# A change to a kernel

A Trainium2 kernel in raw Bass. Each change is traced through the code before it is run; then its result is given, and at the end why.

## The inputs

From the reference program:

~~~python
kernel_name = 'mk_xattn_ffn_d1_seqx_r8_220e33'
~~~

The reference program's inputs, by name, type and shape:

~~~text
x: float32 [8, 256, 256]
ctx_2048: float32 [8, 64, 256]
L0_xattn_Wq: float32 [256, 256]
L0_xattn_bq: float32 [256]
L0_xattn_Wkv: float32 [256, 512]
L0_xattn_bkv: float32 [512]
L0_xattn_Wp: float32 [256, 256]
L0_xattn_bp: float32 [256]
L0_ffn_router_w: float32 [8, 256]
L0_ffn_wg: float32 [8, 256, 256]
L0_ffn_wu: float32 [8, 256, 256]
L0_ffn_wd: float32 [8, 256, 256]
~~~

## The kernel

This version passes the check below. Parts that the changes do not touch are left out, as marked.

~~~python
import concourse.bass as bass
from concourse import mybir
from contextlib import ExitStack
import math
class Signal:
    def __init__(self, sem, per_tile):
        self.sem, self.per_tile = sem, per_tile
    def value(self, tile, nth):
        register, offset = tile
        fixed = self.per_tile * offset + nth
        return fixed if register is None else register * self.per_tile + fixed
def cross_attention_moe(nc, x, ctx_t, wq, wkv, wp, biases, router, w_experts, out):
    fp32, bf16, fp16 = mybir.dt.float32, mybir.dt.bfloat16, mybir.dt.float16
# ... lines 14 to 17 left out
    P = 128
    TOKENS, D = x.shape
    KEYS = ctx_t.shape[1]
    EXPERTS = router.shape[2]
    HEADS = 16
    HD = D // HEADS
    DC = D // P
    KC = KEYS // P
    TILES = TOKENS // P
    PAIRS = HEADS // 2
    PARTS = 3
    BIAS_ROWS = 65
    SLOT = 64
    ROWS = PARTS * HD
    RING = 4
# ... lines 33 to 37 left out
    MAGIC = 1.5 * 2.0 ** 23
    LEVELS = 255.0
    OFFSET = 1024.0
    LN_EPS = 1e-5
    Q_EPS = 1e-5
# ... lines 43 to 46 left out
    with ctx:
        def sb(name, shape, dt):
            return ctx.enter_context(nc.sbuf_tensor(name, shape, dt))
        def pb(name, shape, dt):
            return ctx.enter_context(nc.psum_tensor(name, shape, dt))
        def sem(name):
            return ctx.enter_context(nc.semaphore(name))
        def signal(name, per_tile=1):
            return Signal(sem(name), per_tile)
# ... lines 56 to 64 left out
        bias3 = sb("bias3", [P, 4 * D], bf16)
        ones_b = sb("ones_b", [P, KEYS], bf16)
# ... lines 67 to 75 left out
        tab_t = sb("tab_t", [P, EXPERTS], fp32)
        ident = sb("ident", [P, P], fp32)
# ... lines 78 to 88 stand in the diff
        V = sb("V", [P, KC, D], fp16)
        k_max = sb("k_max", [P, KC, HEADS], fp32)
        k_step = sb("k_step", [P, KC, HEADS], fp32)
        k_inv = sb("k_inv", [P, KC, HEADS], fp32)
        k_s = sb("k_s", [P, KC, D], fp32)
        k_i = sb("k_i", [P, KC, D], fp32)
        k_q = sb("k_q", [P, KC, D], fp32)
        k_r1 = sb("k_r1", [P, KC, D], fp32)
        k_rep = sb("k_rep", [P, KC, HEADS, SLOT], bf16)
# ... lines 98 to 101 left out
        v_i = sb("v_i", [P, DC, KEYS], fp16)
        x_ln = sb("x_ln", [P, 2, D], fp32)
        x_res = sb("x_res", [P, 2, D], fp32)
        bn1 = sb("bn1", [P, 6], fp32)
# ... lines 106 to 111 stand in the diff
        q_step = sb("q_step", [P, HEADS], fp32)
# ... lines 113 to 124 stand in the diff
        z = sb("z", [P, 2, HEADS], fp32)
        rz = sb("rz", [P, HEADS], fp32)
# ... lines 127 to 149 left out
        h_scale = sb("h_scale", [P, 2, 1], fp32)
# ... lines 151 to 155 left out
        h_max = sb("h_max", [P, 1], fp32)
        h_abs = sb("h_abs", [P, 1], fp32)
        h_inv = sb("h_inv", [P, 1], fp32)
        h_mul = sb("h_mul", [P, 1], fp32)
# ... lines 160 to 166 left out
        heads_out = pb("heads_out", [P, 2 * D], fp32)
        front = pb("front", [P, 2 * D], fp32)
        back = pb("back", [P, 2 * D], fp32)
        ffn = pb("ffn", [P, 2 * D], fp32)
        front_b = front[:, :].bitcast(bf16).rearrange("p (n q) -> p n q", q=P)
# ... lines 172 to 176 left out
        got_wp = sem("got_wp")
        got_router = sem("got_router")
        got_experts = [sem(f"got_experts{e}") for e in range(EXPERTS)]
        zero_ready = sem("zero_ready")
        probs_set = sem("probs_set")
        idents_ready = sem("idents_ready")
        ones_ready = sem("ones_ready")
        kv_bias_cleared = sem("kv_bias_cleared")
        qp_bias_cleared = sem("qp_bias_cleared")
        qp_bias_rest = sem("qp_bias_rest")
# ... lines 187 to 194 left out
        kT_ready = sem("kT_ready")
        v_psum = sem("v_psum")
# ... lines 197 to 202 stand in the diff
        w_abs_ready_dve = sem("w_abs_ready_dve")
        w_sum_psum = sem("w_sum_psum")
# ... lines 205 to 212 left out
        y_out = [sem(f"y_out{i}") for i in range(2)]
        bn1_done = signal("bn1_done")
# ... lines 215 to 220 stand in the diff
        q_psum = signal("q_psum")
# ... lines 222 to 234 stand in the diff
        rz_done = signal("rz_done")
        attn_done = signal("attn_done")
# ... lines 237 to 256 left out
        h_scale_done = signal("h_scale_done")
# ... lines 258 to 265 left out
        h_chain = signal("h_chain", 4)
        y_scale_done = signal("y_scale_done")
# ... lines 268 to 274 left out
        KV, QP = slice(0, 2 * D), slice(2 * D, 4 * D)
        key_banks = [a[:, :].bitcast(bf16).rearrange("p (n q) -> p n q", q=P) for a in (back, ffn, heads_out, back)]
        def shift(tile, by):
            return tile[0], tile[1] + by
        def number(tile):
            return tile[1] if tile[0] is None else None
        def exists(tile):
            return tile[0] is not None or 0 <= tile[1] < TILES
        def unit(tile, pair):
            return shift(tile, pair // PAIRS), pair % PAIRS
        def after(eng, what, tile, nth=None):
            if not exists(tile):
                return
            eng.wait_ge(what.sem, what.value(tile, what.per_tile if nth is None else nth))
        def parity(tile):
            return tile[1] % 2
# ... lines 291 to 300 left out
        def carry(eng, name):
            eng.sem_inc(reached[name], 1)
        THIRD_LAST, NEXT_LAST, LAST = (None, TILES - 3), (None, TILES - 2), (None, TILES - 1)
# ... lines 304 to 315 left out
        def by_head(a):
            return a.rearrange("p (h d) -> p h d", d=HD)
        @block.sync
        def _(sp):
            def rows(v, t):
                return v[t[1]] if t[0] is None else v[t[0] + t[1]]
            def load(into, done, t):
                sp.dma_start(into[:, parity(t), :], rows(x_v, t)).then_inc(done[parity(t)], 16)
            sp.dma_start(bias_row[:, :], biases.broadcast_to([BIAS_ROWS, 4 * D])).then_inc(got_bias, 16)
# ... lines 325 to 331 left out
            for c in range(DC):
                sp.wait_ge(v_int_ready, c + 1)
                sp.dma_start_transpose(V[:, :, c * P:(c + 1) * P], v_i[:, c, :]).then_inc(V_ready, 16)
# ... lines 335 to 338 left out
            def turn_probs(t, pair):
# ... lines 340 to 342 left out
                sp.dma_start_transpose(probsT[:, pair % RING, :, :],
                                       probs[:, pair % RING, :, :].rearrange("p a k -> p (a k)")) \
                    .then_inc(probsT_done[pair % RING].sem, 16)
            def store(t):
                sp_after(y_done, t)
                sp.dma_start(rows(out_v, t), y[:, parity(t), :]).then_inc(y_out[parity(t)], 16)
# ... lines 349 to 356 left out
            def tile_work(t):
                ahead, ahead2 = shift(t, 1), shift(t, 2)
                back1, ffn1, ffn2 = shift(t, -1), shift(t, -2), shift(t, -3)
# ... lines 360 to 389 left out
        def _(act):
# ... lines 391 to 419 left out
            def mask_out(t):
                after(act, hm_done, shift(t, -2))
                from_psum(maskT_psum, maskT_done, t, maskT[:, parity(t), :, :], mask_bank(t))
            def gate_out(t):
                from_psum(gu_psum, relu_done, t, g_relu[:, :], gate_bank(t)[:, 0:D], ACT.Relu)
                after(act, relu_done, t)
                after(act, h_done, shift(t, -1))
                nc.scalar.activation(g_square[:, :], g_relu[:, :], ACT.Square).then_inc(square_done.sem, 1)
            def exps(t, pair):
# ... lines 429 to 435 stand in the diff
                    after(act, rz_done, shift(t, -2))
                i, s = pair % 2, pair % RING
                low = probs[:, s, :, :].rearrange("p a b -> p (a b)").bitcast(u8) \
# ... lines 439 to 444 stand in the diff
            def weights_ternary(n):
                for i in range(n + 1, n + W_EACH, 2):
# ... lines 447 to 449 left out
            act.wait_ge(qp_bias_cleared, 1)
            act.wait_ge(got_bias, 16)
            nc.scalar.activation(bias_hi[:, QP], bias_row[:, QP], ACT.Copy).then_inc(qp_bias_chain, 1)
            act.wait_ge(qp_bias_chain, 1)
            nc.scalar.activation(bias3[0:1, QP], bias_hi[0:1, QP], ACT.Copy).then_inc(qp_bias_ready, 1)
            weights_abs(0)
            act.wait_ge(qp_bias_rest, 1)
            nc.scalar.activation(bias_mid[:, QP], bias_r1[:, QP], ACT.Copy).then_inc(qp_bias_chain, 1)
            act.wait_ge(qp_bias_chain, 2)
            nc.scalar.activation(bias3[32:33, QP], bias_mid[32:33, QP], ACT.Copy).then_inc(qp_bias_ready, 1)
            weights_abs(1)
            act.wait_ge(qp_bias_rest, 2)
            nc.scalar.activation(bias3[64:65, QP], bias_row[64:65, QP], ACT.Copy).then_inc(qp_bias_ready, 1)
# ... lines 463 to 471 left out
            act.wait_ge(probs_set, RING // 2)
            exps((None, 0), 0)
            first_norm_out((None, 1))
            def tile_work(t):
                ahead, ahead2 = shift(t, 1), shift(t, 2)
                back1, ffn1, ffn2 = shift(t, -1), shift(t, -2), shift(t, -3)
                for u in range(PAIRS):
# ... lines 479 to 495 left out
                    if u == 7:
                        if exists(ahead2):
                            first_norm_out(ahead2)
            run(act, tile_work)
            attention_out(LAST)
            mask_out(NEXT_LAST)
            second_norm_out(LAST)
            gate_out(NEXT_LAST)
            mask_out(LAST)
            gate_out(LAST)
            after(act, hm_done, NEXT_LAST)
            act.wait_ge(last_hT_psum, 1)
# ... lines 508 to 519 stand in the diff
                after(pool, v_done, t)
                nc.gpsimd.tensor_tensor(r[:, :], var[:, :], minus_half[:, :], ALU.pow).then_inc(done.sem, 1)
            def rounded(t, x, x_ready, nth, inverse, m, m_done, q, q_read, q_done):
                after(pool, x_ready, t, nth)
                carry(pool, "pool")
                nc.gpsimd.tensor_scalar(m[:, :], x[:, :], inverse[:, :], MAGIC, ALU.mult, ALU.add) \
                    .then_inc(m_done.sem, 1)
                after(pool, m_done, t)
                after(pool, q_read, shift(t, -1))
                carry(pool, "pool")
# ... lines 530 to 535 stand in the diff
                t, pair = unit(t, pair)
                if not exists(t):
                    return
                i = pair % 2
                after(pool, max_done, t, pair + 1)
                if pair == 0:
# ... lines 542 to 553 stand in the diff
                for i, scaled in enumerate((q_nscale, q_scale)):
# ... lines 555 to 563 stand in the diff
            pool.wait_ge(qp_bias_chain, 2)
            pool.wait_ge(qp_bias_rest, 1)
            nc.gpsimd.tensor_tensor(bias_row[:, QP], bias_r1[:, QP], bias_mid[:, QP], ALU.subtract) \
                .then_inc(qp_bias_rest, 1)
            for i in range(2):
                nc.gpsimd.memset(y[:, i, :], 0.0).then_inc(y_out[i], 16)
# ... lines 570 to 575 stand in the diff
                after(pool, a_chain, t, 2)
                nc.gpsimd.tensor_tensor(c1[:, :], a_step[:, :], a_step[:, :], ALU.mult).then_inc(c_chain.sem, 1)
            def hidden_scale(t):
                after(pool, sel_done, t)
                nc.gpsimd.tensor_tensor(c2[:, :], a_step[:, :], sel[:, parity(t), 0:1], ALU.mult) \
                    .then_inc(c_chain.sem, 1)
# ... lines 582 to 587 stand in the diff
                after(pool, y_done, shift(t, -1))
                nc.gpsimd.tensor_tensor(y_scale[:, :], h_abs[:, :], sel[:, parity(t), 1:2], ALU.mult) \
                    .then_inc(y_scale_done.sem, 1)
            def weights_scaled(n):
                m, e = n % 3, n // 3
                pool.wait_ge(w_step_ready, 2)
                nc.gpsimd.tensor_scalar(raw(n), raw(n), w_inv[:, m, e:e + 1], MAGIC, ALU.mult, ALU.add) \
                    .then_inc(w_scaled, 1)
            def tile_work(t):
                ahead, ahead2 = shift(t, 1), shift(t, 2)
                back1, ffn1, ffn2 = shift(t, -1), shift(t, -2), shift(t, -3)
                for u in range(PAIRS):
                    bias(t, u + 2)
                    if t[0] is None and 0 <= 8 * t[1] + u - W_FROM < 3 * EXPERTS // W_EACH:
                        for n in range(W_EACH):
# ... lines 603 to 608 stand in the diff
                            result_scale(ffn2)
                    if u == 2:
                        if exists(ahead):
                            q_scales(ahead)
                    if u == 4:
                        if exists(ahead2):
                            first_rstd(ahead2)
                        if exists(ffn1):
# ... lines 617 to 647 stand in the diff
            dve.wait_ge(kv_bias_cleared, 1)
# ... lines 649 to 651 left out
            nc.vector.tensor_copy(bias3[0:1, KV], bias_hi[0:1, KV]).then_inc(kv_bias_ready, 1)
            nc.vector.tensor_tensor(bias_r1[:, KV], bias_row[:, KV], bias_hi[:, KV], ALU.subtract) \
# ... lines 654 to 657 left out
            nc.vector.tensor_copy(bias3[32:33, KV], bias_mid[32:33, KV]).then_inc(kv_bias_ready, 1)
            nc.vector.tensor_tensor(bias_row[:, KV], bias_r1[:, KV], bias_mid[:, KV], ALU.subtract) \
                .then_inc(kv_bias_chain, 1)
            dve.wait_ge(kv_bias_chain, 4)
            nc.vector.tensor_copy(bias3[64:65, KV], bias_row[64:65, KV]).then_inc(kv_bias_ready, 1)
            def first_stats(t):
                arrived(dve, x_ln_in, t)
# ... lines 665 to 677 stand in the diff
                                        op=ALU.max, apply_absolute_value=True).then_inc(q_chain.sem, 1)
                after(dve, q_chain, t, 1)
                after(dve, q_scale_done, shift(t, -1))
                nc.vector.tensor_scalar(q_step[:, :], q_max[:, :], 1.0 / 127.0, S_EPS * math.sqrt(HD),
                                        ALU.mult, ALU.max).then_inc(q_chain.sem, 1)
# ... lines 683 to 685 left out
            def query_scaled(t):
                after(dve, q_chain, t, 3)
                nc.vector.tensor_tensor(by_head(q_s[:, :]), by_head(front[:, 0:D]),
                                        q_inv[:, :].unsqueeze(2).broadcast_to([P, HEADS, HD]),
# ... lines 690 to 704 stand in the diff
                    return
                after(dve, scores_done, t, pair + 1)
                nc.vector.tensor_reduce(s_max[:, pair % 2, :], scores[pair % 2][:, :, :], axis=AX.X, op=ALU.max) \
# ... lines 708 to 711 left out
            nc.vector.memset(minus_off[:, :], -OFFSET)
            for e in range(EXPERTS):
# ... lines 714 to 720 stand in the diff
                return slice(i * KC // 2, (i + 1) * KC // 2)
            def heads_of(a, i):
                return a[:, half(i), :].rearrange("p k (h d) -> p (k h) d", d=HD)
            def flat(a, i):
                return a[:, half(i), :].rearrange("p k h -> p (k h)")
            def spread(a, i):
                return flat(a, i).unsqueeze(2).broadcast_to([P, KC // 2 * HEADS, HD])
            def part(j, i):
                return k_rep[:, half(i), :, j * HD:(j + 1) * HD].rearrange("p k h d -> p (k h) d")
            def key_max(i):
                dve.wait_ge(k_psum, (i + 1) * KC // 2)
# ... lines 732 to 744 left out
            def key_rounded(i):
                dve.wait_ge(k_chain[i], 4)
                nc.vector.tensor_scalar(k_i[:, half(i), :], k_s[:, half(i), :], MAGIC, MAGIC,
                                        ALU.add, ALU.subtract).then_inc(k_chain[i], 1)
# ... lines 749 to 766 left out
            def key_part_2(i):
                dve.wait_ge(k_chain[i], 10)
                if i == 0:
                    dve.wait_ge(ones_ready, 2)
# ... lines 771 to 793 left out
            key_rest_1(1)
# ... lines 795 to 802 stand in the diff
                                        apply_absolute_value=True).then_inc(v_chain, 1)
            dve.wait_ge(v_chain, DC)
            nc.vector.tensor_scalar(v_step[:, :], v_max[:, :], 1.0 / 127.0, S_EPS, ALU.mult, ALU.max) \
# ... lines 806 to 809 left out
            for c in range(DC):
                nc.vector.tensor_scalar(v_s[:, c, :], scores[1][:, c, :], v_inv[:, c:c + 1], MAGIC,
                                        ALU.mult, ALU.add).then_inc(v_chain, 1)
# ... lines 813 to 818 left out
            def output_rows():
                dve.wait_ge(got_wp, 16)
                for c in range(DC):
                    nc.vector.tensor_scalar(wp_sb[:, c, :], wp_raw[:, c, :], v_step[:, c:c + 1], 0.0,
                                            ALU.mult, ALU.add).then_inc(wp_ready, 1)
# ... lines 824 to 830 left out
            def weight_steps():
                dve.wait_ge(w_sum_psum, 1)
                nc.vector.tensor_scalar(w_step[:, :, :].rearrange("p m e -> p (m e)"), ffn[:, 0:3 * EXPERTS],
                                        1.0 / (D * D), Q_EPS, ALU.mult, ALU.max).then_inc(w_step_ready, 1)
                dve.wait_ge(w_step_ready, 1)
                nc.vector.reciprocal(w_inv[:, :, :], w_step[:, :, :]).then_inc(w_step_ready, 1)
                nc.vector.tensor_tensor(tab_t[:, :], w_step[:, 0, :], w_step[:, 0, :], ALU.mult).then_inc(w_chain, 1)
# ... lines 838 to 840 left out
                nc.vector.tensor_tensor(tab[:, 0, :], tab_t[:, :], w_step[:, 1, :], ALU.mult).then_inc(w_chain, 1)
            def weights_ternary(n):
# ... lines 843 to 846 left out
                for i in range(n, n + W_EACH, 2):
                    dve.wait_ge(w_clipped, i // 2 + 1)
                    nc.vector.tensor_scalar(made(i), made(i), -1.0, 1.0, ALU.max, ALU.mult).then_inc(w_ready, 1)
            def sums_inverse(t):
                after(dve, exp_done, t)
                after(dve, attn_done, shift(t, -1))
                nc.vector.reciprocal(rz[:, :], z[:, parity(t), :]).then_inc(rz_done.sem, 1)
# ... lines 854 to 874 left out
            def second_norm(t):
                after(dve, rstd2_done, t)
                after(dve, lnT2_psum, shift(t, -1))
                nc.vector.tensor_scalar(ln2[:, :], x2[:, x2_slot(t), :], mv2[:, 0:1], rstd2[:, :],
                                        ALU.subtract, ALU.mult).then_inc(ln2_done.sem, 1)
# ... lines 880 to 883 left out
            def input_step(t):
                after(dve, a_chain, t, 1)
                after(dve, h_scale_done, shift(t, -1))
                nc.vector.tensor_scalar(a_step[:, :], a_max[:, :], 1.0 / 127.0, Q_EPS / 127.0,
                                        ALU.mult, ALU.max).then_inc(a_chain.sem, 1)
# ... lines 889 to 908 left out
            def expert_steps(t):
                after(dve, mask_done, t)
                nc.vector.tensor_tensor(sel_t[:, :, :], mask[:, :].unsqueeze(1).broadcast_to([P, 2, EXPERTS]),
                                        tab[:, :, :], ALU.mult).then_inc(sel_chain.sem, 1)
# ... lines 913 to 916 left out
            def by_expert(t, c, to, src, src_done, done, free):
                if c == 0:
                    after(dve, maskT_done, t)
                    after(dve, src_done, t)
                    after(dve, free, shift(t, -1))
                nc.vector.tensor_tensor(to[:, c, :, :], maskT[:, parity(t), :, :],
                                        src[:, c, :].unsqueeze(1).broadcast_to([P, EXPERTS, P]),
                                        ALU.mult).then_inc(done.sem, 1)
            def hidden(t):
                after(dve, square_done, t)
                after(dve, h_m_done, shift(t, -1))
                nc.vector.tensor_tensor(h[:, :], g_square[:, :], gate_bank(t)[:, D:2 * D], ALU.mult) \
                    .then_inc(h_done.sem, 1)
            def hidden_max(t):
# ... lines 931 to 949 stand in the diff
                arrived(dve, y_out, t)
                p = parity(t)
                nc.vector.scalar_tensor_tensor(out=y[:, p, :], in0=ffn[:, 0:D], scalar=y_scale[:, :],
                                               in1=x2[:, x2_slot(t), :], op0=ALU.mult, op1=ALU.add) \
                    .then_inc(y_done.sem, 1)
            def tile_work(t):
                ahead, ahead2 = shift(t, 1), shift(t, 2)
                back1, ffn1, ffn2 = shift(t, -1), shift(t, -2), shift(t, -3)
                for u in range(PAIRS):
                    maxima(t, u + 2)
                    if number(t) == 0 and u + 1 < len(ABS_COUNTS):
# ... lines 961 to 963 left out
                    if u == 0:
                        if exists(ffn2):
# ... lines 966 to 973 stand in the diff
                        if exists(ffn1):
                            by_expert(ffn1, 0, am, aT, aT_done, am_done, gu_psum)
                        if exists(back1):
                            sums_inverse(back1)
                        if exists(ahead):
                            query_steps(ahead)
                        if exists(back1):
                            heads_normalised(back1)
                    if u == 2:
                        if exists(ffn2):
                            by_expert(ffn2, 0, hm, hT, hT_done, hm_done, y_psum)
                        if exists(ahead):
                            query_inverse(ahead)
                            query_scaled(ahead)
                            query_rounded(ahead)
                    if u == 3:
                        if exists(ahead2):
# ... lines 991 to 998 stand in the diff
                        if exists(back1):
                            residual(back1)
                        if exists(ahead2):
                            first_aggregate(ahead2)
                        if exists(back1):
                            second_stats(back1)
                        if exists(ffn1):
                            by_expert(ffn1, 1, am, aT, aT_done, am_done, gu_psum)
                        if exists(back1):
                            second_aggregate(back1)
# ... lines 1009 to 1016 stand in the diff
                            input_step(back1)
                            input_inverse(back1)
                    if u == 7:
                        if exists(back1):
                            logit_max(back1)
                        if exists(ffn1):
                            hidden(ffn1)
                        if exists(back1):
                            logit_rank(back1)
                        if exists(ffn1):
                            hidden_max(ffn1)
# ... lines 1028 to 1035 stand in the diff
                        weight_steps()
                    if t[0] is None and 0 <= 8 * t[1] + u - W_FROM - 1 < 3 * EXPERTS // W_EACH:
                        weights_ternary(W_EACH * (8 * t[1] + u - W_FROM - 1))
# ... lines 1039 to 1045 stand in the diff
            by_expert(NEXT_LAST, 0, am, aT, aT_done, am_done, gu_psum)
            by_expert(THIRD_LAST, 0, hm, hT, hT_done, hm_done, y_psum)
# ... lines 1048 to 1050 left out
            by_expert(THIRD_LAST, 1, hm, hT, hT_done, hm_done, y_psum)
# ... lines 1052 to 1055 left out
            by_expert(NEXT_LAST, 1, am, aT, aT_done, am_done, gu_psum)
            result(THIRD_LAST)
# ... lines 1058 to 1060 left out
            expert_mask(LAST)
            expert_steps(LAST)
# ... lines 1063 to 1080 stand in the diff
            result(LAST)
        @block.tensor
        def _(pe):
            def add_bias(to, which):
                nc.tensor.matmul(to, ones_b[:, 0:P], bias3[:, which * D:(which + 1) * D], start=True, stop=False)
            def product(to, lhs, rhs, biased=False):
                for c in range(DC):
                    last = nc.tensor.matmul(to, lhs(c), rhs(c), start=(c == 0 and not biased), stop=(c == DC - 1))
                return last
            def turn_norm(t, bank, ln, done, psum):
                after(pe, done, t)
                for c in range(DC):
                    last = nc.tensor.transpose(bank[:, c * P:(c + 1) * P], ln[:, c * P:(c + 1) * P], ident[:, :])
                last.then_inc(psum.sem, 1)
            def queries(t, c):
                if c == 0:
                    after(pe, lnT1_done, t)
                    add_bias(front[:, 0:D], 2)
                ins = nc.tensor.matmul(front[:, 0:D], lnT1[:, c, :], wq_sb[:, c, :], start=False, stop=(c == DC - 1))
# ... lines 1100 to 1109 stand in the diff
                t, pair = unit(t, pair)
                if not exists(t):
                    return
                if pair == 0:
                    after(pe, qT_done, t)
                before, b_pair = unit(t, pair - 2)
                for j in range(2):
                    after(pe, exp_done, before, 2 * b_pair + j + 1)
                    r = slice(j * SLOT, j * SLOT + ROWS)
                    last = nc.tensor.matmul(scores[pair % 2][:, j, :], qT[r, parity(t), pair, :],
                                            kT[r, pair, :], start=True, stop=True)
                last.then_inc(scores_done.sem, 1)
            def values(t, pair):
                t, pair = unit(t, pair)
                if not exists(t):
                    return
# ... lines 1126 to 1134 stand in the diff
                    for k in range(KC):
                        last = nc.tensor.matmul(heads_out[:, hd * HD:(hd + 1) * HD],
                                                probsT[:, pair % RING, j * KC + k, :],
                                                V[:, k, hd * HD:(hd + 1) * HD], start=False,
                                                stop=(hd == HEADS - 1 and k == KC - 1))
                last.then_inc(pv_done.sem, 1)
            pe.wait_ge(ones_ready, 1)
            pe.wait_ge(kv_bias_ready, 3)
            pe.wait_ge(got_kv, 32)
            for k in range(KC):
# ... lines 1145 to 1159 left out
            for k in range(KC):
# ... lines 1161 to 1163 left out
                for p in range(PAIRS):
                    last = nc.tensor.transpose(key_banks[k][:, p, :],
                                               k_rep[:, k, 2 * p:2 * p + 2, :].rearrange("p h s -> p (h s)"),
                                               ident_b[:, :])
                last.then_inc(kT_psum, 1)
# ... lines 1169 to 1171 left out
            pe.wait_ge(kT_ready, KC)
# ... lines 1173 to 1178 left out
            def gate_up(t, part):
# ... lines 1180 to 1188 left out
                for i in range(part * each, (part + 1) * each):
                    c, e = i // EXPERTS, i % EXPERTS
                    last = nc.tensor.matmul(gate_bank(t), am[:, c, e, :],
                                            gu_w[:, c, e, :, :].rearrange("p a n -> p (a n)"),
                                            start=(i == 0), stop=(i == DC * EXPERTS - 1))
                if part == FFN_PARTS - 1:
                    last.then_inc(gu_psum.sem, 1)
# ... lines 1196 to 1208 left out
            def spread_mask(t):
                after(pe, mask_done, t)
                for e in range(EXPERTS):
                    last = nc.tensor.transpose(mask_bank(t)[:, e, :], mask[:, e:e + 1].broadcast_to([P, P]),
                                               ident_b[:, :])
                last.then_inc(maskT_psum.sem, 1)
            def down(t, part):
# ... lines 1216 to 1223 left out
                for i in range(part * each, (part + 1) * each):
                    c, e = i // EXPERTS, i % EXPERTS
                    last = nc.tensor.matmul(ffn[:, 0:D], hm[:, c, e, :], dn_w[:, c, e, :],
                                            start=(i == 0), stop=(i == DC * EXPERTS - 1))
                if part == FFN_PARTS - 1:
                    last.then_inc(y_psum.sem, 1)
# ... lines 1230 to 1238 left out
            def tile_work(t):
                ahead, ahead2 = shift(t, 1), shift(t, 2)
                back1, ffn1, ffn2 = shift(t, -1), shift(t, -2), shift(t, -3)
# ... lines 1242 to 1312 left out
            for c in range(DC):
                last = nc.tensor.transpose(front_b[:, c, :], h_q[:, c * P:(c + 1) * P], ident_b[:, :])
            last.then_inc(last_hT_psum, 1)
# ... lines 1316 to 1322 left out
    batch, tokens, dim = a["x"].shape
# ... lines 1324 to 1347 left out
~~~

## The check

Each version is built for the chip and then run in the instruction-level simulator with its race detector on. The run must end, and the outputs must be finite and agree with the reference within bounds. A version can fail by a data race, a semaphore race, a deadlock, NaN or inf, wrong values, a read of memory that it has not written, or a refusal by the build. The simulator fills memory that was never written with NaN and refuses most reads of bytes that still belong to an earlier tile.

## Change 1, to the kernel above

~~~diff
--- before.py
+++ after.py
@@ -78,11 +78,13 @@
         ident_b = sb("ident_b", [P, P], bf16)
         ones = sb("ones", [P, P], fp32)
         minus_off = sb("minus_off", [P, P], fp16)
+        V_half = sb("V_half", [P, KC // 2, D], fp16)
+        V_sum = sb("V_sum", [P, D], fp16)
         minus_half = sb("minus_half", [P, 1], fp32)
+        minus_one = sb("minus_one", [P, 1], fp32)
         eps = sb("eps", [P, 1], fp32)
         minus_magic = sb("minus_magic", [P, 1], fp32)
         first_exp = sb("first_exp", [P, 1], fp32)
-        ln_levels = sb("ln_levels", [P, 2], fp32)
         head_scale = sb("head_scale", [P, 2, HEADS], fp32)
         order = sb("order", [P, EXPERTS], fp32)
         kT = sb("kT", [P, PAIRS, KEYS], bf16)
@@ -106,6 +108,7 @@
         mv1 = sb("mv1", [P, 2], fp32)
         var1 = sb("var1", [P, 1], fp32)
         rstd1 = sb("rstd1", [P, 1], fp32)
+        mean1 = sb("mean1", [P, 1], fp32)
         ln1 = sb("ln1", [P, D], fp32)
         lnT1 = sb("lnT1", [P, DC, P], fp32)
         q_max = sb("q_max", [P, HEADS], fp32)
@@ -113,12 +116,10 @@
         q_inv = sb("q_inv", [P, HEADS], fp32)
         q_s = sb("q_s", [P, D], fp32)
         q_i = sb("q_i", [P, D], bf16)
-        q_rep = sb("q_rep", [P, HEADS, SLOT // HD, HD], bf16)
         q_scale = sb("q_scale", [P, 2, HEADS], fp32)
         q_nscale = sb("q_nscale", [P, 2, HEADS], fp32)
         qT = sb("qT", [P, 2, PAIRS, P], bf16)
         s_max = sb("s_max", [P, 2, 2], fp32)
-        nb0 = sb("nb0", [P, 2, 2], fp32)
         nb = sb("nb", [P, 2, 2], fp32)
         probs = sb("probs", [P, RING, 2, KEYS], fp16)
         probsT = sb("probsT", [P, RING, 2 * KC, P], fp16)
@@ -197,6 +198,8 @@
         v_chain = sem("v_chain")
         v_int_ready = sem("v_int_ready")
         V_ready = sem("V_ready")
+        V_half_ready = sem("V_half_ready")
+        V_sum_ready = sem("V_sum_ready")
         wp_ready = sem("wp_ready")
         reached = {e: sem(f"reached_{e}") for e in ("sp", "pool", "dve")}
         w_abs_ready = sem("w_abs_ready")
@@ -215,6 +218,7 @@
         mv1_done = signal("mv1_done")
         var1_done = signal("var1_done")
         rstd1_done = signal("rstd1_done")
+        mean1_done = signal("mean1_done")
         ln1_done = signal("ln1_done")
         lnT1_psum = signal("lnT1_psum")
         lnT1_done = signal("lnT1_done")
@@ -222,13 +226,11 @@
         q_chain = signal("q_chain", 4)
         q_scale_done = signal("q_scale_done", 2)
         q_i_done = signal("q_i_done")
-        q_rep_done = signal("q_rep_done")
         qT_psum = signal("qT_psum")
         qT_done = signal("qT_done")
         scores_done = signal("scores_done", PAIRS)
         max_done = signal("max_done", PAIRS)
-        nb0_done = signal("nb0_done", PAIRS)
-        nb_done = signal("nb_done", PAIRS)
+        nb_done = signal("nb_done", HEADS)
         exp_done = signal("exp_done", HEADS)
         probsT_done = [signal(f"probsT_done{i}", 16 * PAIRS // RING) for i in range(RING)]
         pv_done = signal("pv_done", PAIRS)
@@ -429,7 +431,6 @@
                 t, pair = unit(t, pair)
                 if not exists(t):
                     return
-                after(act, nb_done, t, pair + 1)
                 before, b_pair = unit(t, pair - RING)
                 after(act, probsT_done[b_pair % RING], before, 16 * (b_pair // RING + 1))
                 if pair == 0:
@@ -439,6 +440,7 @@
                     .rearrange("p (a b two) -> p a b two", a=2, two=2)
                 for j in range(2):
                     hd = 2 * pair + j
+                    after(act, nb_done, t, hd + 1)
                     nc.scalar.activation(low[:, j, :, 0], scores[i][:, j, :], ACT.Exp,
                                          bias=nb[:, i, j:j + 1], scale=q_scale[:, parity(t), hd:hd + 1],
                                          accum_out=z[:, parity(t), hd:hd + 1]).then_inc(exp_done.sem, 1)
@@ -508,12 +510,14 @@
             nc.scalar.activation(hT[:, :, :], front_b[:, 0:DC, :], ACT.Copy).then_inc(hT_done.sem, 16)
         @block.gpsimd
         def _(pool):
+            nc.gpsimd.memset(ones_b[:, :], 1.0).then_inc(ones_ready, 1)
+            nc.gpsimd.memset(bias3[:, QP].bitcast(fp32), 0.0).then_inc(qp_bias_cleared, 1)
             pool.wait_ge(zero_ready, 1)
             nc.gpsimd.affine_select(out=ident[:, :], in_=ident[:, :], compare_op=ALU.not_equal, fill=1.0,
                                     base=0, pattern=[[-1, P]], channel_multiplier=1).then_inc(idents_ready, 1)
-            nc.gpsimd.memset(bias3[:, QP].bitcast(fp32), 0.0).then_inc(qp_bias_cleared, 1)
-            nc.gpsimd.memset(ones_b[:, :], 1.0).then_inc(ones_ready, 1)
             nc.gpsimd.memset(k_rep[:, :, :, ROWS:SLOT].rearrange("p k h s -> p (k h) s"), 0.0).then_inc(ones_ready, 1)
+            for i in range(RING // 2):
+                nc.gpsimd.memset(probs[:, 2 * i:2 * i + 2, :, :], OFFSET).then_inc(probs_set, 1)
             def rstd(t, mv, mv_done, var, v_done, r, done):
                 after(pool, mv_done, t)
                 nc.gpsimd.tensor_tensor(var[:, :], mv[:, 1:2], eps[:, :], ALU.add).then_inc(v_done.sem, 1)
@@ -530,6 +534,13 @@
                 nc.gpsimd.tensor_scalar(q[:, :], m[:, :], -MAGIC, 1.0, ALU.add, ALU.mult).then_inc(q_done.sem, 1)
             def first_rstd(t):
                 rstd(t, mv1, mv1_done, var1, var1_done, rstd1, rstd1_done)
+                nc.gpsimd.tensor_tensor(mean1[:, :], mv1[:, 0:1], minus_one[:, :], ALU.mult).then_inc(mean1_done.sem, 1)
+            def first_norm(t):
+                after(pool, rstd1_done, t)
+                after(pool, mean1_done, t)
+                after(pool, lnT1_psum, shift(t, -1))
+                nc.gpsimd.tensor_scalar(ln1[:, :], x_ln[:, parity(t), :], mean1[:, :], rstd1[:, :],
+                                        ALU.add, ALU.mult).then_inc(ln1_done.sem, 1)
             def second_rstd(t):
                 rstd(t, mv2, mv2_done, var2, var2_done, rstd2, rstd2_done)
             def bias(t, pair):
@@ -542,12 +553,10 @@
                     after(pool, q_scale_done, t)
                 before, b_pair = unit(t, pair - 2)
                 after(pool, exp_done, before, 2 * b_pair + 2)
-                nc.gpsimd.tensor_tensor(nb0[:, i, :], s_max[:, i, :],
-                                        q_nscale[:, parity(t), 2 * pair:2 * pair + 2], ALU.mult) \
-                    .then_inc(nb0_done.sem, 1)
-                after(pool, nb0_done, t, pair + 1)
-                nc.gpsimd.tensor_tensor(nb[:, i, :], nb0[:, i, :], ln_levels[:, :], ALU.add) \
-                    .then_inc(nb_done.sem, 1)
+                for j in range(2):
+                    hd = 2 * pair + j
+                    nc.gpsimd.tensor_scalar(nb[:, i, j:j + 1], s_max[:, i, j:j + 1], q_nscale[:, parity(t), hd:hd + 1],
+                                            math.log(LEVELS), ALU.mult, ALU.add).then_inc(nb_done.sem, 1)
             def q_scales(t):
                 after(pool, q_chain, t, 2)
                 after(pool, exp_done, shift(t, -2))
@@ -555,9 +564,9 @@
                     nc.gpsimd.tensor_tensor(scaled[:, parity(t), :], q_step[:, :], head_scale[:, i, :],
                                             ALU.mult).then_inc(q_scale_done.sem, 1)
             first_rstd((None, 0))
-            for i in range(RING // 2):
-                nc.gpsimd.memset(probs[:, 2 * i:2 * i + 2, :, :], OFFSET).then_inc(probs_set, 1)
+            first_norm((None, 0))
             first_rstd((None, 1))
+            first_norm((None, 1))
             pool.wait_ge(qp_bias_chain, 1)
             nc.gpsimd.tensor_tensor(bias_r1[:, QP], bias_row[:, QP], bias_hi[:, QP], ALU.subtract) \
                 .then_inc(qp_bias_rest, 1)
@@ -570,6 +579,11 @@
             q_scales((None, 0))
             bias((None, 0), 0)
             bias((None, 0), 1)
+            pool.wait_ge(V_ready, 16 * DC)
+            nc.gpsimd.tensor_tensor(V_half[:, :, :], V[:, 0:KC // 2, :], V[:, KC // 2:KC, :], ALU.add) \
+                .then_inc(V_half_ready, 1)
+            pool.wait_ge(V_half_ready, 1)
+            nc.gpsimd.tensor_tensor(V_sum[:, :], V_half[:, 0, :], V_half[:, 1, :], ALU.add).then_inc(V_sum_ready, 1)
             def input_rounded(t):
                 rounded(t, ln2, a_chain, 3, a_inv, a_m, a_m_done, a_q, aT_done, a_q_done)
             def input_square(t):
@@ -582,6 +596,15 @@
                 after(pool, c_chain, t)
                 nc.gpsimd.tensor_tensor(h_scale[:, parity(t), :], c1[:, :], c2[:, :], ALU.mult) \
                     .then_inc(h_scale_done.sem, 1)
+            def hidden_abs(t):
+                after(pool, h_chain, t, 1)
+                after(pool, h_scale_done, t)
+                nc.gpsimd.tensor_scalar(h_abs[:, :], h_max[:, :], h_scale[:, parity(t), :], Q_EPS,
+                                        ALU.mult, ALU.max).then_inc(h_chain.sem, 1)
+            def hidden_factor(t):
+                after(pool, h_chain, t, 3)
+                nc.gpsimd.tensor_scalar(h_mul[:, :], h_inv[:, :], h_scale[:, parity(t), :], 127.0,
+                                        ALU.mult, ALU.mult).then_inc(h_chain.sem, 1)
             def hidden_rounded(t):
                 rounded(t, h, h_chain, 4, h_mul, h_m, h_m_done, h_q, hT_done, h_q_done)
             def result_scale(t):
@@ -603,6 +626,7 @@
                             weights_scaled(W_EACH * (8 * t[1] + u - W_FROM) + n)
                     if u == 0:
                         if exists(ffn2):
+                            hidden_factor(ffn2)
                             hidden_rounded(ffn2)
                     if u == 1:
                         if exists(ffn2):
@@ -617,31 +641,41 @@
                             hidden_scale(ffn1)
                         if exists(back1):
                             second_rstd(back1)
+                    if u == 5:
+                        if exists(ahead2):
+                            first_norm(ahead2)
                     if u == 6:
                         if exists(back1):
                             input_rounded(back1)
                     if u == 7:
                         if exists(back1):
                             input_square(back1)
+                        if exists(ffn1):
+                            hidden_abs(ffn1)
             run(pool, tile_work)
+            hidden_factor(THIRD_LAST)
             hidden_rounded(THIRD_LAST)
             result_scale(THIRD_LAST)
             hidden_scale(NEXT_LAST)
             second_rstd(LAST)
             input_rounded(LAST)
             input_square(LAST)
+            hidden_abs(NEXT_LAST)
+            hidden_factor(NEXT_LAST)
             hidden_rounded(NEXT_LAST)
             result_scale(NEXT_LAST)
             hidden_scale(LAST)
+            hidden_abs(LAST)
+            hidden_factor(LAST)
             hidden_rounded(LAST)
             result_scale(LAST)
         @block.vector
         def _(dve):
             nc.vector.memset(ident[:, :], 0.0)
             nc.vector.memset(minus_half[:, :], -0.5)
+            nc.vector.memset(minus_one[:, :], -1.0)
             nc.vector.memset(eps[:, :], LN_EPS)
             nc.vector.memset(minus_magic[:, :], -MAGIC)
-            nc.vector.memset(ln_levels[:, :], math.log(LEVELS))
             nc.vector.memset(head_scale[:, 0, :], -1.0 / math.sqrt(HD))
             nc.vector.memset(head_scale[:, 1, :], 1.0 / math.sqrt(HD)).then_inc(zero_ready, 1)
             nc.vector.memset(bias3[:, KV].bitcast(fp32), 0.0).then_inc(kv_bias_cleared, 1)
@@ -665,13 +699,9 @@
                 nc.vector.bn_stats(bn1[:, :], x_ln[:, parity(t), :]).then_inc(bn1_done.sem, 1)
             def first_aggregate(t):
                 after(dve, bn1_done, t)
+                after(dve, mean1_done, shift(t, -1))
                 carry(dve, "dve")
                 nc.vector.bn_aggr(mv1[:, :], bn1[:, :]).then_inc(mv1_done.sem, 1)
-            def first_norm(t):
-                after(dve, rstd1_done, t)
-                after(dve, lnT1_psum, shift(t, -1))
-                nc.vector.tensor_scalar(ln1[:, :], x_ln[:, parity(t), :], mv1[:, 0:1], rstd1[:, :],
-                                        ALU.subtract, ALU.mult).then_inc(ln1_done.sem, 1)
             def query_steps(t):
                 after(dve, q_psum, t)
                 nc.vector.tensor_reduce(q_max[:, :], by_head(front[:, 0:D]), axis=AX.X,
@@ -690,15 +720,9 @@
                                         ALU.mult).then_inc(q_chain.sem, 1)
             def query_rounded(t):
                 after(dve, q_chain, t, 4)
-                after(dve, q_rep_done, shift(t, -1))
+                after(dve, qT_psum, shift(t, -1))
                 nc.vector.tensor_scalar(q_i[:, :], q_s[:, :], MAGIC, MAGIC, ALU.add, ALU.subtract) \
                     .then_inc(q_i_done.sem, 1)
-            def query_copies(t):
-                after(dve, q_i_done, t)
-                after(dve, qT_psum, shift(t, -1))
-                nc.vector.tensor_copy(q_rep[:, :, :, :],
-                                      by_head(q_i[:, :]).unsqueeze(2).broadcast_to([P, HEADS, SLOT // HD, HD])) \
-                    .then_inc(q_rep_done.sem, 1)
             def maxima(t, pair):
                 t, pair = unit(t, pair)
                 if not exists(t):
@@ -714,7 +738,6 @@
                 nc.vector.memset(order[:, e:e + 1], float(EXPERTS - e))
             dve.wait_ge(idents_ready, 1)
             nc.vector.tensor_copy(ident_b[:, :], ident[:, :]).then_inc(idents_ready, 1)
-            first_norm((None, 0))
             first_stats((None, 1))
             first_aggregate((None, 1))
             def half(i):
@@ -795,8 +818,6 @@
             query_scaled((None, 0))
             key_part_2(1)
             query_rounded((None, 0))
-            first_norm((None, 1))
-            query_copies((None, 0))
             for c in range(DC):
                 dve.wait_ge(v_psum, c + 1)
                 nc.vector.tensor_reduce(v_max[:, c:c + 1], scores[1][:, c, :], axis=AX.X, op=ALU.max,
@@ -931,19 +952,9 @@
                 after(dve, h_done, t)
                 nc.vector.tensor_reduce(h_max[:, :], h[:, :], axis=AX.X, op=ALU.max, apply_absolute_value=True) \
                     .then_inc(h_chain.sem, 1)
-            def hidden_abs(t):
-                after(dve, h_chain, t, 1)
-                after(dve, h_scale_done, t)
-                after(dve, y_scale_done, shift(t, -1))
-                nc.vector.tensor_scalar(h_abs[:, :], h_max[:, :], h_scale[:, parity(t), :], Q_EPS,
-                                        ALU.mult, ALU.max).then_inc(h_chain.sem, 1)
             def hidden_inverse(t):
                 after(dve, h_chain, t, 2)
                 nc.vector.reciprocal(h_inv[:, :], h_abs[:, :]).then_inc(h_chain.sem, 1)
-            def hidden_factor(t):
-                after(dve, h_chain, t, 3)
-                nc.vector.tensor_scalar(h_mul[:, :], h_inv[:, :], h_scale[:, parity(t), :], 127.0,
-                                        ALU.mult, ALU.mult).then_inc(h_chain.sem, 1)
             def result(t):
                 after(dve, y_psum, t)
                 after(dve, y_scale_done, t)
@@ -966,8 +977,6 @@
                             hidden_inverse(ffn2)
                         if exists(ffn1):
                             expert_steps(ffn1)
-                        if exists(ffn2):
-                            hidden_factor(ffn2)
                         if exists(ffn1):
                             expert_select(ffn1)
                     if u == 1:
@@ -991,8 +1000,6 @@
                             first_stats(ahead2)
                         if exists(ffn2):
                             by_expert(ffn2, 1, hm, hT, hT_done, hm_done, y_psum)
-                        if exists(ahead):
-                            query_copies(ahead)
                     if u == 4:
                         if exists(ffn2):
                             result(ffn2)
@@ -1009,8 +1016,6 @@
                     if u == 5:
                         if exists(back1):
                             second_norm(back1)
-                        if exists(ahead2):
-                            first_norm(ahead2)
                     if u == 6:
                         if exists(back1):
                             input_max(back1)
@@ -1028,8 +1033,6 @@
                         if exists(back1):
                             logit_top(back1)
                             expert_mask(back1)
-                        if exists(ffn1):
-                            hidden_abs(ffn1)
                     if number(t) == 0 and u == WP_AT:
                         output_rows()
                     if t[0] is None and 8 * t[1] + u == W_FROM - 1:
@@ -1039,7 +1042,6 @@
             run(dve, tile_work)
             hidden_inverse(THIRD_LAST)
             sums_inverse(LAST)
-            hidden_factor(THIRD_LAST)
             heads_normalised(LAST)
             expert_steps(NEXT_LAST)
             expert_select(NEXT_LAST)
@@ -1063,18 +1065,14 @@
             expert_select(LAST)
             hidden(NEXT_LAST)
             hidden_max(NEXT_LAST)
-            hidden_abs(NEXT_LAST)
             by_expert(LAST, 0, am, aT, aT_done, am_done, gu_psum)
             hidden_inverse(NEXT_LAST)
-            hidden_factor(NEXT_LAST)
             by_expert(LAST, 1, am, aT, aT_done, am_done, gu_psum)
             for c in range(DC):
                 by_expert(NEXT_LAST, c, hm, hT, hT_done, hm_done, y_psum)
             hidden(LAST)
             hidden_max(LAST)
-            hidden_abs(LAST)
             hidden_inverse(LAST)
-            hidden_factor(LAST)
             result(NEXT_LAST)
             for c in range(DC):
                 by_expert(LAST, c, hm, hT, hT_done, hm_done, y_psum)
@@ -1100,10 +1098,10 @@
                 if c == DC - 1:
                     ins.then_inc(q_psum.sem, 1)
             def turn_queries(t):
-                after(pe, q_rep_done, t)
+                after(pe, q_i_done, t)
                 for p in range(PAIRS):
-                    last = nc.tensor.transpose(front_b[:, p, :],
-                                               q_rep[:, 2 * p:2 * p + 2, :, :].rearrange("p h r d -> p (h r d)"),
+                    copies = by_head(q_i[:, :])[:, 2 * p:2 * p + 2, :].unsqueeze(2)
+                    last = nc.tensor.transpose(front_b[:, p, :], copies.broadcast_to([P, 2, SLOT // HD, HD]),
                                                ident_b[:, :])
                 last.then_inc(qT_psum.sem, 1)
             def score(t, pair):
@@ -1126,9 +1124,9 @@
                 if pair == 0:
                     if number(t) == 0:
                         pe.wait_ge(V_ready, 16 * DC)
+                        pe.wait_ge(V_sum_ready, 1)
                     after(pe, attn_done, shift(t, -1))
-                    for k in range(KC):
-                        nc.tensor.matmul(heads_out[:, 0:D], minus_off[:, :], V[:, k, :], start=(k == 0), stop=False)
+                    nc.tensor.matmul(heads_out[:, 0:D], minus_off[:, :], V_sum[:, :], start=True, stop=False)
                 after(pe, probsT_done[pair % RING], t, 16 * (pair // RING + 1))
                 for j in range(2):
                     hd = 2 * pair + j
~~~

### Trace

**Step 1, hunks in order.**
- Buffers: adds `V_half`, `V_sum`, `minus_one`, `mean1`. Drops `ln_levels`, `q_rep`, `nb0`.
- Semaphores: adds `V_half_ready`, `V_sum_ready`, `mean1_done`. Drops `q_rep_done` and `nb0_done`. `nb_done` goes from 8 to 16 per tile.
- Scalar: the `nb_done` wait moves inside the head loop.
- Pool start: `ones_b`, the QP half of `bias3` and `probs` are set earlier.
- Pool gains `mean1`, `first_norm`, the one-instruction bias, `V_half`/`V_sum`, `hidden_abs` and `hidden_factor`.
- Vector: those functions and `query_copies` leave. `first_aggregate` gains a `mean1_done` wait, and `query_rounded` waits for `qT_psum`.
- Tensor: `turn_queries` reads `q_i` through a broadcast. `values` issues one offset matmul instead of KC.

**Step 2, sizes.** `key_banks` has four entries, one per k, so KC = 4. `ROWS = PARTS * HD` must fit SLOT = 64, and `front_b[:, p, :]` for 8 pairs fills a 2 KiB bank, so 2·D = 512. This gives D = 256, HD = 16, DC = 2. `V_half` costs 1024 B and `V_sum` 512 B, while `q_rep` returns 2048 B. Space does not grow materially.

**Step 3, early memsets.** Does PE's `wait_ge(ones_ready, 1)` still mean `ones_b`? `ones_b` is the first increment and `k_rep` the second, both on Pool, as before. `minus_one` is written before the `head_scale` memset that increments `zero_ready`, and Pool waits for that before `first_rstd`. ACT still waits for `probs_set` at 2. The QP and KV columns of `bias3` are disjoint.

**Step 4, mean1.** `rstd` waits `mv1_done`; then `mean1` reads `mv1[:, 0:1]`. Could DVE overwrite `mv1`? `after(dve, mean1_done, shift(t, -1))` stands before `bn_aggr`, and the var add precedes the mean product with a `var1_done` wait between them. `first_norm` waits both `rstd1_done` and `mean1_done`, so both scalars have landed. The next `pow` into `rstd1` follows `ln1` on Pool with a `var1_done` wait between; each Q7 core handles its own partitions in order. The value is (x + (−mean))·rstd, unchanged.

**Step 5, x_ln and ln1.** Pool reads `x_ln` with no DMA wait of its own. DVE has `arrived(...)`, then `bn1_done`, then `mv1_done`, for which Pool waits. `ln1` is protected from PE by `lnT1_psum` of t−1. The load side in SP is left out; `ln1_done` keeps its name and count. PE needs `ident` for `turn_norm(0)`: `ln1_done` used to come from DVE after its `idents_ready` wait. Now it comes from Pool, which made `ident` earlier and has since waited on its own `var1_done`. That order survives.

**Step 6, does Pool's earlier start block?** `first_norm((None, 1))` waits `lnT1_psum` = 1 ahead of the QP bias subtractions. PE's `turn_norm(0)` needs `ln1_done` = 1, already given, and `add_bias(front, 2)` sits inside `queries`, after `lnT1_done`. So the QP bias is not needed for the transpose. `ln1` for tile 1 needs `mv1_done` = 2, which DVE gives after `mean1_done` = 1, already issued. ACT waits for `qp_bias_rest` before its norm copy of tile 1, but the count Pool waits for comes from PE alone. PE's exact order there is left out; no printed line closes a cycle.

**Step 7, bias.** Pair 0 of tile 0 increments `nb_done` to 1 and 2; the exps wait 1 and 2. Pair 7 gives 15 and 16; tile 1 begins at 17. Slot reuse: pair 2 waits `exp_done` for both heads of pair 0. Can DVE rewrite `s_max[:, 0]` while Pool reads head 1? `scores_done` of pair 2 needs exp of head 1, which waited for `nb_done` = 2. The formula s·q_nscale + ln 255 is the same, and all operands are fp32 in SBUF.

**Step 8, V_sum.** Pool waits `V_ready` at 16·DC, the whole total, so both transposes landed. Two adds with a `V_half_ready` wait sum four chunks of integers up to 127; 508 is exact in fp16. One matmul with −1024 gives the same sum, and `start=True` covers the same D columns. Could `values(0, 0)` wait for ever on `V_sum_ready`? Pool reaches it after `bias((None,0),1)`, which needs scores 0 and 1 only; the loop's `maxima(t, u + 2)` places those before it. `V_ready` comes from DVE's value rounding and SP, with no Pool step behind the wait.

**Step 9, h_chain.** DVE increments 1 and 3, Pool 2 and 4. Can `hidden_max(t+1)` supply the fourth count early? It waits `h_done(t+1)`; `hidden(t+1)` waits `h_m_done(t)`, and that instruction waited for count 4. No. `h_max` reuse: DVE's `hidden_inverse(t)` waited for count 2 first. `h_inv` reuse: `hidden_inverse(t+1)` waits for `hidden_abs(t+1)`, later on Pool than `hidden_factor(t)`. `h_abs`: `result_scale(t)` precedes `hidden_scale(t+1)` on Pool, in loop and tail, and `hidden_abs(t+1)` waits for the latter's `h_scale_done`, so the dropped `y_scale_done` wait guarded nothing else. `h_scale` is waited for explicitly.

**Step 10, blocking at u = 7.** Pool waits for DVE's `hidden_max(ffn1)`. Before it, DVE needs maxima of pair 1 of t+1, thus exp of pair 7 of t, whose bias Pool issued at u = 5. ACT's exps up to (t+1, 0) use the bias from u = 6. At the next u = 0, `hidden_factor` waits for `hidden_inverse`, which follows only maxima and count 2. In the tail Pool's order, abs, factor, rounded, matches DVE's max, inverse, result. At u = 5 `first_norm(ahead2)` waits `lnT1_psum(ahead)`, which precedes the q_psum used at u = 1.

**Step 11, queries.** `q_i` is rewritten only after `qT_psum(t−1)`, so the removed copy's guard is replaced. Does an earlier `q_i_done` let PE overwrite `front` too soon? It follows `q_s`, the last read of `front` by DVE, and the DVE work formerly between reads no `front`. The new operand has free dims [2, 4, 16] with steps 16, 0, 1: three free dims, 128 elements, the same order as `q_rep`. An operand is step/count pairs in four dimensions, as the Trainium skill's SBUF page states, so the pattern fits, and the partition dim is untouched. Whether the builder wants a flat operand is not shown; `mask` already uses a zero step, but in two dims.

**Step 12, weighing.** No printed line gives a race, a cycle, or a changed value. The riskiest new access is the unflattened broadcast into the transpose, with a possible build refusal. Next is the start-up wait on `lnT1_psum`, closed by `add_bias` lying after `lnT1_done`. Among shared buffers, `mv1` is the most exposed, and the `mean1_done` wait closes it. The forecast is a pass.

Verdict before the run: it passes the check (chance of passing: 77 in 100).

### Result

The version was refused by the build.

~~~text
AssertionError: matmul: the stationary operand (lhsT) lowers to [[256, 128], [16, 2], [0, 4], [1, 16]], which must be a [K, M] pattern with exactly one free dimension (got 4 dims including the partition dim); slice or rearrange lhsT so its free dims merge (the compiler back end: "RHS AP can only have one free dimension")
  line 1343, in kernel: cross_attention_moe(nc, *args, out)
  line 1080, in cross_attention_moe: @block.tensor
  line 1167, in _: turn_queries((None, 0))
  line 1104, in turn_queries: last = nc.tensor.transpose(front_b[:, p, :], copies.broadcast_to([P, 2, SLOT // HD, HD]),
~~~

## Trying a fix

The message shows that the input of `transpose` is lowered as the stationary operand, which may have one free dimension. `copies.broadcast_to([P, 2, SLOT // HD, HD])` gives `[256, 128]` for the partitions, then `[16, 2]`, `[0, 4]` and `[1, 16]`: the zero step of the four copies keeps the free dimensions from merging. Step 11 counted dimensions against the general operand limit; step 12 named the refusal only as a risk. The change brought it about by reading `q_i` in place of the stored `q_rep`. A repair has to supply 128 contiguous elements per pair without restoring the second Vector instruction. `query_rounded` can write the copies itself: the repeat then stands in a Vector input, as in the former `query_copies`. The other printed transposes merge to one dimension, `mask` included.

~~~diff
--- before.py
+++ after.py
@@ -116,5 +116,5 @@
         q_inv = sb("q_inv", [P, HEADS], fp32)
         q_s = sb("q_s", [P, D], fp32)
-        q_i = sb("q_i", [P, D], bf16)
+        q_i = sb("q_i", [P, HEADS, SLOT // HD, HD], bf16)
         q_scale = sb("q_scale", [P, 2, HEADS], fp32)
         q_nscale = sb("q_nscale", [P, 2, HEADS], fp32)
@@ -722,6 +722,7 @@
                 after(dve, q_chain, t, 4)
                 after(dve, qT_psum, shift(t, -1))
-                nc.vector.tensor_scalar(q_i[:, :], q_s[:, :], MAGIC, MAGIC, ALU.add, ALU.subtract) \
-                    .then_inc(q_i_done.sem, 1)
+                nc.vector.tensor_scalar(q_i[:, :, :, :],
+                                        by_head(q_s[:, :]).unsqueeze(2).broadcast_to([P, HEADS, SLOT // HD, HD]),
+                                        MAGIC, MAGIC, ALU.add, ALU.subtract).then_inc(q_i_done.sem, 1)
             def maxima(t, pair):
                 t, pair = unit(t, pair)
@@ -1101,6 +1102,6 @@
                 after(pe, q_i_done, t)
                 for p in range(PAIRS):
-                    copies = by_head(q_i[:, :])[:, 2 * p:2 * p + 2, :].unsqueeze(2)
-                    last = nc.tensor.transpose(front_b[:, p, :], copies.broadcast_to([P, 2, SLOT // HD, HD]),
+                    last = nc.tensor.transpose(front_b[:, p, :],
+                                               q_i[:, 2 * p:2 * p + 2, :, :].rearrange("p h r d -> p (h r d)"),
                                                ident_b[:, :])
                 last.then_inc(qT_psum.sem, 1)
~~~

Each pair now reads 128 adjacent bf16 elements, one free dimension, in the order that `q_rep` had. `q_i_done` and the `qT_psum` wait guard the larger buffer with unchanged counts. `q_i` grows from 512 to 2048 bytes per partition, so with `V_half` and `V_sum` the total is about 1 KiB above the passing kernel. The main risks are a left-out use of `q_i` and a race or start-up cycle that the refusal hid. A pass is likelier. Chance of passing: 80 in 100.

The patched version failed with a data race.

~~~text
RaceCondition: Single-core race (core 0)
WRITE(bn1) without proper synchronization with prior op READ(bn1) which is DVE instruction #17, but this WRITE is only synchronized with DVE instructions through #16.
Prior Instruction I-2136 : DVE BNStatsAggregate out=[dt.float32@mv1_set:[[2, 128], [1, 2]]] in=[dt.float32@bn1_set:[[6, 128], [1, 6]]]  update:S[mv1_done]++1
Current Instruction I-2150 : DVE BNStats wait:S[x_ln_in1]>=16 out=[dt.float32@bn1_set:[[6, 128], [1, 6]]] in=[dt.float32@x_ln_set+256:[[512, 128], [1, 256]]]  update:S[bn1_done]++1
~~~

### A second try, on top of the first

The refusal is gone, so the first cause and its patch held for the build; a second fault, which the refusal had hidden, now shows. I-2136 is `bn_aggr` of tile 0: it reads `bn1` as DVE instruction #17 and increments `mv1_done`. I-2150 is `bn_stats` of tile 1, which rewrites `bn1`; it waits for `x_ln_in1` alone and is synchronised only through #16. Before the change, `first_norm((None, 0))` stood between them on Vector and waited for `rstd1_done`, which Pool gives after `mv1_done`. Moving `first_norm` to Pool removed that wait. The new `mean1_done` wait stands in `first_aggregate`, after the rewrite. The repair must order `bn_stats` behind the previous aggregate. A wait in `first_stats` for `mv1_done` of the previous tile does so at start-up and for `first_stats(ahead2)` in the loop.

~~~diff
--- before.py
+++ after.py
@@ -696,4 +696,5 @@
             nc.vector.tensor_copy(bias3[64:65, KV], bias_row[64:65, KV]).then_inc(kv_bias_ready, 1)
             def first_stats(t):
+                after(dve, mv1_done, shift(t, -1))
                 arrived(dve, x_ln_in, t)
                 nc.vector.bn_stats(bn1[:, :], x_ln[:, parity(t), :]).then_inc(bn1_done.sem, 1)
~~~

The wait counts the increment of the very instruction that reads `bn1`. Vector issues that aggregate earlier, and Pool's part in it needs nothing later from Vector, so no cycle is added; tile 0 skips the wait. The next increment of `mv1_done` comes after the wait. The other moved functions, `hidden_abs` and `hidden_factor`, keep their order through `h_chain` and `h_scale_done`. The remaining risk is a left-out access that relied on `ln1_done` coming from Vector. Chance of passing: 77 in 100.

The patched version passed the check.

The run confirms that both patches together pass the check; the patched version was not run on a chip. They cure the refusal and the race on `bn1`. `query_rounded` now stores every copy that the transposes read, so the transposes no longer read a `q_i` that holds each element once, and no separate copy instruction returns. The first try asked for "128 contiguous elements per pair", which is stricter than the message: the one free dimension may have another step, as the zero step of the `mask` transpose shows. The `mv1_done` wait adds one point of order per tile after the first; its use in the loop was not tested alone.

## Why change 1 failed

The message supplies the deciding rule: a stationary operand must be a [K, M] pattern with exactly one free dimension. Neither join is possible here. The copy step would have to be 1·16 = 16 and is 0; that zero step keeps the head dimension from merging too. The 128 elements are the right count, but not one stepped run. Before the change the stored `q_rep`, flattened in the call, protected the transpose.

The second run adds a rule of order. A Vector instruction that rewrites a buffer needs a wait or an explicit drain that covers the last Vector read of it; standing later in the same queue does not satisfy the race detector. For `bn1` that cover was indirect: the wait of `first_norm` for Pool's `rstd1_done` implied that `bn_aggr` was complete.

On a chip. The build refuses this version, so no program exists and nothing reaches a chip.

The trace in hindsight. Step 11 went wrong. It wrote the pattern correctly, "free dims [2, 4, 16] with steps 16, 0, 1", then closed on the SBUF page's general 4-D layout. That layout did not establish the narrower form demanded of a stationary operand. It left "Whether the builder wants a flat operand is not shown" and step 12 still forecast a pass, though it named this access the riskiest.

The code gave a strong hint. The removed call flattened `q_rep` with `"p h r d -> p (h r d)"`, the key transpose flattens `k_rep` in the same way, and `gate_up` flattens a moving operand. The comparison with `mask` was weak: `mask[:, e:e + 1].broadcast_to([P, P])` has one free dimension.

Step 4 also checked `mv1` but not `bn1`, and step 12 called `mv1` the most exposed of the shared buffers. The run after the first try reported the race on `bn1`, so step 12's "No printed line gives a race" was false too: the diff removes `first_norm((None, 0))` from directly before `first_stats((None, 1))`. Listing what each wait of the removed `first_norm` had covered on Vector would have shown it; the patched version restores that cover with `mv1_done`.

To carry over. When a change feeds a transpose or matmul a broadcast view in place of a stored copy, lower the stationary operand to step and count pairs and check that its free dimensions merge into exactly one. When it moves a function to another engine, check which later writes on the old engine relied on the waits that leave with it.
